# A change to a kernel

A Trainium2 kernel in raw Bass. Each change is traced through the code before it is run; then its result is given, and at the end why.

## The inputs

The reference program's inputs, by name, type and shape:

~~~text
x: float32 [8, 2048, 64]
adj: float32 [8, 2048, 2048]
nodemask: float32 [8, 2048]
L0_gnn_U: float32 [2048, 16]
L0_gnn_w_scale: float32 []
L1_gnn_W0: float32 [64, 128]
L1_gnn_b0: float32 [128]
L1_gnn_W1: float32 [128, 128]
L1_gnn_b1: float32 [128]
L1_gnn_W2: float32 [128, 128]
L1_gnn_b2: float32 [128]
L1_gnn_Wout: float32 [128, 64]
L1_gnn_bout: float32 [64]
L2_gnn_weight: float32 [64, 64]
L2_gnn_bias: float32 [64]
L3_gnn_weight: float32 [64, 64]
L3_gnn_bias: float32 [64]
L3_gnn_gamma: float32 [64]
L3_gnn_beta: float32 [64]
~~~

## The kernel

This version passes the check below. Parts that the changes do not touch are left out, as marked.

~~~python
import concourse.bass as bass
from concourse import mybir
from contextlib import ExitStack
F32 = mybir.dt.float32
F16 = mybir.dt.float16
BF16 = mybir.dt.bfloat16
ALU = mybir.AluOpType
ACT = mybir.ActivationFunctionType
AX = mybir.AxisListType
P = 128
B, N, C, H = 8, 2048, 64, 128
T = N // P
TP = T // 2
W = 512
HALF = T // 2
RING = 4
Q = N // W
TQ = W // P
R = 16
NC_ = T * C
KP = Q // 2
LAYERS = 3
LN_EPS = 1e-5
DEG_EPS = 1e-12
BN_EPS = 1e-5
NORM_FLOOR = 1e-12
def build(nc, x_in, adj, mask_in, ut, wscale, w0, w1, w2, wout, l2w, l3w, b0, b1, b2, bout, l2b, l3b,
          gamma, beta, ident_in, fold_in, pick_in, out):
    ctx = ExitStack()
    with ctx:
        def sb(name, shape, dt=F32):
            return ctx.enter_context(nc.sbuf_tensor(name, shape, dt))
        def sem(name):
            return ctx.enter_context(nc.semaphore(name))
        def sems(name, n):
            return [sem(f"{name}{i}") for i in range(n)]
        y_all = nc.dram_tensor("y_all", (B, P, NC_), F32).ap()
        x3_all = nc.dram_tensor("x3_all", (B, P, NC_), F32).ap()
        at = sb("at", [P, 2, T, N], F16)
        pair = sb("pair", [P, 2, 2, N], F16)
        col_ring = sb("col_ring", [P, Q, TQ, P])
        row_ring = sb("row_ring", [P, Q, W])
# ... lines 43 to 45 left out
        ht = sb("ht", [P, N])
# ... lines 47 to 49 left out
        count = sb("count", [P, B])
# ... lines 51 to 64 left out
        l3ws = sb("l3ws", [P, C])
# ... lines 66 to 81 left out
        tmp = rows[:, :, :].rearrange("p a w -> p (a w)")
        sq = gate[:, :, :].rearrange("p a w -> p (a w)")
        k_slot = pair[:, :, :, :].rearrange("p s h n -> p s (h n)").bitcast(F32)
        acc = ctx.enter_context(nc.psum_tensor("acc", [P, Q, W], F32))
        side = ctx.enter_context(nc.psum_tensor("side", [P, 2, 2, W], F32))
        turn, uu = side[:, :, 0, :], side[:, :, 1, :]
        u_in = sem("u_in")
        consts_in = sem("consts_in")
        const_made = sem("const_made")
        b0_in = sem("b0_in")
        u_step = sem("u_step")
        u_rounded = sem("u_rounded")
        col_in = sems("col_in", Q)
        row_in = sems("row_in", Q)
        x_in_done = sem("x_in_done")
        turned = sems("turned", Q)
        uu_done = sems("uu_done", Q)
        at_hi = sems("at_hi", Q)
        at_lo = sems("at_lo", Q)
        row_used = sems("row_used", Q)
        gated = sems("gated", Q)
        k_done = sems("k_done", Q)
        k_summed = sem("k_summed")
# ... lines 105 to 113 left out
        evac = sem("evac")
        proj = sem("proj")
        y_proj = sem("y_proj")
# ... lines 117 to 178 left out
        EPI = 3
        HC = HALF * C
        def half(ap, h):
            return ap[:, h * HC:(h + 1) * HC]
        def tiles(ap, h):
            return half(ap, h).rearrange("p (t c) -> p t c", c=C)
        def spread(ap, h):
            return ap[:, h * HALF:(h + 1) * HALF].unsqueeze(2).broadcast_to([P, HALF, C])
        def over_tiles(ap, n, w):
            return ap.unsqueeze(1).broadcast_to([P, n, w])
        def at_q(part_, i, q):
            return at[:, part_, bass.ds(i, 1), q * W:(q + 1) * W].rearrange("p a w -> p (a w)")
        def natural(e, h):
            home = acc[:, KP + h, :] if e == 3 else turn[:, h, :]
            return home.rearrange("p (t c) -> p t c", c=C)
# ... lines 194 to 196 left out
        PRODS = KP
        def evacs(b, e, n):
            return b * 4 * KP + e * KP + n
        AGGS = KP + 2 * Q
        def aggs(b, k, n):
            return b * AGGS + (KP + (k - 1) * Q if k else 0) + n
        ORDERS = (None, tuple(q + g * KP for q in range(KP) for g in range(2)), tuple(range(Q)))
        def bank(c):
            return (c + KP) % Q
        HT3 = KP * W
        N_CONSTS = 5 + 8 + 2 + 5 + 1 + 1
        W0_STEP = 8
        U_STEPS = W0_STEP + 3 * 4 + 3
        MEANS, INVERSE, ROOT, NEWTON = [9 * C + k * 2 * T for k in range(4)]
        OPEN = 1
        OPEN_K = 2
        OPEN_L2 = RING
        def start_at_one(eng, *opened):
            for s in opened:
                eng.sem_inc(s, OPEN)
        block = ctx.enter_context(nc.Block())
        @block.sync
        def _(sp):
            def blocks(b, i, col_free, row_free):
                for q in range(Q):
                    for free, count in col_free:
                        sp.wait_ge(free[q], count)
                    sp.dma_start(col_ring[:, q, :, :],
                                 adj[bass.ds(b, 1), q * W:(q + 1) * W, bass.ds(i * P, P)]
                                 .rearrange("a (t p) c -> p (a t) c", p=P)).then_inc(col_in[q], 16)
                    for free, count in row_free:
                        sp.wait_ge(free[q], count)
                    sp.dma_start(row_ring[:, q, :], row_block(b, i, q)).then_inc(row_in[q], 16)
            def row_block(b, i, q):
                return adj[bass.ds(b, 1), bass.ds(i * P, P), q * W:(q + 1) * W].rearrange("a p c -> p (a c)")
            for dst, src in ((ident, ident_in), (w1s, w1), (w2s, w2), (wouts, wout), (mask, mask_in)):
                sp.dma_start(dst[:, :], src).then_inc(consts_in, 16)
            for h in range(2):
                sp.dma_start(w0s[h * C:(h + 1) * C, :], w0).then_inc(consts_in, 16)
                sp.dma_start(fold[h * C:(h + 1) * C, :], fold_in).then_inc(consts_in, 16)
                sp.dma_start(l2ws[h * C:(h + 1) * C, :], l2w).then_inc(consts_in, 16)
                sp.dma_start(l3ws[h * C:(h + 1) * C, :], l3w).then_inc(consts_in, 16)
            for n, v in enumerate((b1, b2)):
                sp.dma_start(bias[:, n, :], v.partition_broadcast(P)).then_inc(consts_in, 16)
            for n, v in enumerate((bout, l2b, l3b, gamma, beta)):
                sp.dma_start(cbias[:, n, :], v.partition_broadcast(P)).then_inc(consts_in, 16)
            sp.dma_start(wsc[:, :], wscale.partition_broadcast(P)).then_inc(consts_in, 16)
            sp.dma_start(w0row, w0[C - 1, :].partition_broadcast(P)).then_inc(consts_in, 16)
            with sp.Fori(0, B) as b:
                sp.wait_ge(l2_used, b * T - RING + 2 + OPEN_L2)
                blocks(b, 0, [], [])
                blocks(b, 1, [(turned, b * T + 1 + OPEN)], [(row_used, b * T + 1 + OPEN)])
                sp.wait_ge(x3_out, (b + 1) * 16)
                sp.wait_ge(x_lo, b * 4 + OPEN)
                sp.dma_start(x[:, :], x_in[bass.ds(b, 1), :, :].rearrange("a p n -> p (a n)")).then_inc(x_in_done, 16)
                with sp.Fori(2, T) as i:
                    blocks(b, i, [(turned, b * T + i + OPEN)], [(row_used, b * T + i + OPEN)])
                for i in range(T):
                    if i < 2:
                        for q in range(Q):
                            sp.wait_ge((row_used, turned)[i][q], (b + 1) * T + OPEN)
                    elif i < RING:
                        sp.wait_ge(agg, aggs(b, i - 1, Q))
                    else:
                        sp.wait_ge(l2_used, b * T + i - RING + 1 + OPEN_L2)
                    sp.dma_start(l2_ring[i % RING], adj[bass.ds(b, 1), i * P:(i + 1) * P, :]
                                 .rearrange("a p c -> p (a c)")).then_inc(l2_in[i % RING], 16)
            yf = at[:, 0, 0:8, :].rearrange("p a n -> p (a n)").bitcast(F32)
            xf = at[:, 0, 8:16, :].rearrange("p a n -> p (a n)").bitcast(F32)
            sp.wait_ge(y_out, 16 * (B + 1))
            sp.wait_ge(x3_out, 16 * (B + 1))
            sp.wait_ge(at_used, B * T + T)
            for b in range(B):
                sp.dma_start(yf[:, b * NC_:(b + 1) * NC_], y_all[b]).then_inc(fy_in[b], 16)
            for b in range(B):
                sp.dma_start(xf[:, b * NC_:(b + 1) * NC_], x3_all[b]).then_inc(fx_in[b], 16)
            for b in range(B):
                sp.wait_ge(z_out, b + 1)
                sp.dma_start(out[b], xf[:, b * NC_:(b + 1) * NC_]).then_inc(f_out, 16)
            sp.wait_ge(f_out, 16 * B)
        @block.tensor
        def _(pe):
            def unit(b, i, q):
                n = b * T + i
                pe.wait_ge(col_in[q], (n + 1) * 16)
                before, more = (q + 2) % Q, int(q >= 2)
                pe.wait_ge(at_lo[before], n + more + OPEN)
                for t in range(TQ):
                    mm = nc.tensor.transpose(turn[:, q % 2, t * P:(t + 1) * P], col_ring[:, q, t, :], ident[:, :])
                mm.then_inc(turned[q], 1)
                pe.wait_ge(gated[before], n + more + OPEN)
                nc.tensor.matmul(uu[:, q % 2, :], ul[:, bass.ds(i * P, P)], ur[:, q * W:(q + 1) * W],
                                 start=True, stop=True).then_inc(uu_done[q], 1)
            def k_pair(n, s, q, first=False, last=False):
                pe.wait_ge(v_done, n + 1)
                for g in range(2):
                    c = (q + g * KP) * W
                    mm = nc.tensor.matmul(acc[g * C:(g + 1) * C, q, :], v[:, s, :], k_slot[:, s, c:c + W],
                                          start=first, stop=last)
                mm.then_inc(k_used[q], 1)
            def project(e, weights, c):
                for t in range(c * TQ, (c + 1) * TQ):
                    mm = nc.tensor.matmul(natural(e, t // HALF)[:, t % HALF, :], ht[:, t * P:(t + 1) * P],
                                          weights, start=True, stop=True)
                if c % 2:
                    mm.then_inc(proj, 1)
            def project_halves(e, b, weights):
                base = HT3 if e == 3 else 0
                for g in range(2):
                    rows_ = slice(g * C, (g + 1) * C)
                    for q in range(KP):
                        pe.wait_ge(evac, evacs(b, e, KP if e == 3 else q + 1))
                        for t in range(TQ):
                            a = base + q * W + t * P
                            mm = nc.tensor.matmul(natural(e, g)[:, q * TQ + t, :], ht[rows_, a:a + P], weights[rows_, :],
                                                  start=True, stop=True)
                    mm.then_inc(y_proj if e == 3 else proj, 1)
            def hidden(b, n):
                q, g = divmod(n, 2)
                rows_ = slice(g * C, (g + 1) * C)
                pe.wait_ge(evac, evacs(b, 1, q + 1))
                nc.tensor.matmul(uu[:, n % 2, :], w0s[rows_, :], ht[rows_, q * W:(q + 1) * W], start=True, stop=True)\
                  .then_inc(hid_mm, 1)
            def messages(b, k, m):
                pe.wait_ge(relu, (b * LAYERS + k - 1) * Q + m + 1)
                n = (b * 2 + k - 1) * Q + m
                if k > 1 or m >= 2:
                    pe.wait_ge(msg_f, n - 1)
                for t in range(TQ):
                    a = (ORDERS[k][m] * TQ + t) * P
                    mm = nc.tensor.matmul(turn[:, m % 2, t * H:(t + 1) * H], ht[:, a:a + P], (w1s, w2s)[k - 1][:, :],
                                          start=True, stop=True)
                mm.then_inc(msg_mm, 1)
            def agg_step(b, k, c, j, start=False, stop=False):
                s = k - 1
                hi = pair[:, s, 0, bass.ds(j * P, P)]
                lo = pair[:, s, 1, bass.ds(j * P, P)]
                out_c = acc[:, bank(c), :]
                nc.tensor.matmul(out_c, hi, at_q(0, j, c), start=start, stop=False)
                nc.tensor.matmul(out_c, hi, at_q(1, j, c), start=False, stop=False)
                return nc.tensor.matmul(out_c, lo, at_q(0, j, c), start=False, stop=stop)
            def aggregate(b, k, c):
                agg_step(b, k, c, 0, start=True)
                with pe.Fori(1, T - 1, 2) as j:
                    agg_step(b, k, c, j)
                    agg_step(b, k, c, j + 1)
                agg_step(b, k, c, T - 1, stop=True).then_inc(agg, 1)
            def aggregate_tiles(b, k, c, g):
                for t in range(TQ):
                    mm = agg_step(b, k, c, ORDERS[k][g] * TQ + t, start=(g + t == 0), stop=(g == Q - 1 and t == TQ - 1))
                if g == Q - 1:
                    mm.then_inc(agg, 1)
            def first_aggregates(b, k, between):
                for g in range(2):
                    pe.wait_ge(msg_lo, (b * 2 + k - 1) * Q + g + 1)
                    aggregate_tiles(b, k, 0, g)
                    for step in between[g]:
                        step()
                for g in range(2):
                    aggregate_tiles(b, k, 1, g)
                for g in range(2, Q):
                    pe.wait_ge(msg_lo, (b * 2 + k - 1) * Q + g + 1)
                    for c in range(2):
                        aggregate_tiles(b, k, c, g)
            def x_pair(i, q, home, first=False, last=False):
                for n, (part_, h) in enumerate(((0, 0), (0, 1), (1, 0))):
                    for g in range(2):
                        c = (q + g * KP) * W
                        mm = nc.tensor.matmul(acc[g * C:(g + 1) * C, home, :], xs[:, i, part_ * C:(part_ + 1) * C],
                                              at[:, h, i, c:c + W], start=(first and n == 0), stop=(last and n == 2))
                return mm
            def x_pairs(q, lo, hi):
                for i in range(lo, hi):
                    mm = x_pair(i, q, q, first=(i == 0), last=(i == T - 1))
                if hi == T:
                    mm.then_inc(agg, 1)
            def row_product(b, i):
                pe.wait_ge(l2_in[i % RING], (b * (T // RING) + i // RING + 1) * 16)
                for q in range(KP):
                    for g in range(2):
                        c = (q + g * KP) * W
                        mm = nc.tensor.matmul(acc[g * C:(g + 1) * C, q, :], x[:, i * C:(i + 1) * C],
                                              l2_ring[i % RING][:, c:c + W], start=(i == 0), stop=(i == T - 1))
                    if i == T - 1 and q == 0:
                        mm.then_inc(prod, 1)
                mm.then_inc(l2_used, 1)
            def at_product(i, q):
                mm = x_pair(i, q, KP + q, first=(i == 0), last=(i == T - 1))
                if q == KP - 1:
                    mm.then_inc(at_used, 1)
                elif i == T - 1:
                    mm.then_inc(prod, 1)
            def add_x(q):
                for n in range(TQ):
                    for part_ in range(2):
                        for g in range(2):
                            t = (q + g * KP) * TQ + n
                            nc.tensor.matmul(acc[g * C:(g + 1) * C, KP + q, n * P:(n + 1) * P],
                                             xs[:, t, part_ * C:(part_ + 1) * C], ident16[:, :], start=False, stop=False)
            def layer_3(b):
                pe.wait_ge(x_lo, b * 4 + 3 + OPEN)
                for i in range(HALF):
                    for q in range(KP):
                        at_product(i, q)
                pe.wait_ge(x_lo, b * 4 + 4 + OPEN)
                for q in range(KP):
                    add_x(q)
                for q in range(KP):
                    for i in range(HALF, T):
                        at_product(i, q)
                project_halves(3, b, l3ws)
            def layers_3_and_0(b):
                pe.wait_ge(e_sum, b * 2 * EPI - 1)
                unit(b, 0, 0)
                pe.wait_ge(x_lo, b * 4 - 1 + OPEN)
                for q in range(KP):
                    at_product(0, q)
                pe.wait_ge(e_sum, b * 2 * EPI)
                unit(b, 0, 1)
                for q in range(KP):
                    at_product(1, q)
                for i in range(T):
# ... lines 419 to 428 left out
                    if i == 1:
                        pe.wait_ge(x_lo, b * 4 + OPEN)
                    if i in (1, 2):
                        add_x(i - 1)
            def two_stripes(b, jj, first=False):
                n = b * T + jj * 2
                if first:
                    k_pair(n - 2, 0, 0, first=True)
                for s in range(2):
                    for q in range(Q):
                        if not (first and s == 0 and q < 2):
                            unit(b, jj * 2 + s, q)
                        if q == 0:
                            k_pair(n + s - 2, s, 1, first=(first and s == 0))
                        elif q == Q - 1:
                            k_pair(n + s - 1, 1 - s, 0)
            def layer_0(b):
                for k in range(2 * Q + 2):
                    unit(b, k // Q, k % Q)
                two_stripes(b, 1, first=True)
                with pe.Fori(2, TP) as jj:
                    two_stripes(b, jj)
            def layers_0_to_2(b, with_y=False):
                n = b * T
                k_pair(n + T - 2, 0, 1)
                for q in range(KP):
                    k_pair(n + T - 1, 1, q, last=True)
                pe.wait_ge(at_lo[3], (b + 1) * T + OPEN)
                project_halves(0, b, fold)
                if with_y:
                    project_halves(3, b - 1, l3ws)
                if type(b) is int and b == 0:
                    pe.wait_ge(u_step, U_STEPS)
                pe.wait_ge(x_lo, b * 4 + 1 + OPEN)
                pe.wait_ge(gated[3], (b + 1) * T + OPEN)
                x_pairs(0, 0, HALF)
                pe.wait_ge(x_lo, b * 4 + 2 + OPEN)
                x_pairs(0, HALF, T)
                x_pairs(1, 0, HALF)
                hidden(b, 0)
                hidden(b, 1)
                x_pairs(1, HALF, HALF + 4)
                messages(b, 1, 0)
                messages(b, 1, 1)
                x_pairs(1, HALF + 4, T)
                if with_y:
                    pe.wait_ge(y_bias, b * 2 + OPEN)
                first_aggregates(b, 1, [[lambda: hidden(b, 2), lambda: hidden(b, 3)],
                                        [lambda: messages(b, 1, 2), lambda: messages(b, 1, 3)]])
                aggregate(b, 1, 2)
                messages(b, 2, 0)
                messages(b, 2, 1)
                aggregate(b, 1, 3)
                messages(b, 2, 2)
                first_aggregates(b, 2, [[lambda: messages(b, 2, 3)], []])
                aggregate(b, 2, 2)
                pe.wait_ge(msg_f, (b + 1) * 2 * Q)
                for c in range(Q):
                    if c == 2:
                        aggregate(b, 2, 3)
                    pe.wait_ge(relu, (b * LAYERS + 2) * Q + c + 1)
                    project(1, wouts[:, :], c)
                for i in range(T):
                    if i % HALF == 0:
                        pe.wait_ge(e_x, b * 2 * EPI + 2 + i // HALF + 1)
                    row_product(b, i)
                project_halves(2, b, l2ws)
            start_at_one(pe, *turned)
            pe.sem_inc(l2_used, OPEN_L2)
            for used in k_used:
                pe.sem_inc(used, OPEN_K)
            pe.sem_inc(at_used, T)
            pe.wait_ge(u_step, W0_STEP - 1)
            pe.wait_ge(const_made, 1)
            layer_0(0)
            pe.wait_ge(b0_in, 32)
            layers_0_to_2(0)
# ... lines 506 to 510 left out
            pe.wait_ge(sums_ready, 1)
            nc.tensor.matmul(acc[:, 0, 0:C + 1], all_ones[:, :], ht[:, 0:C + 1], start=True, stop=True).then_inc(sums_mm, 1)
            pe.wait_ge(sums_ready, 2)
            nc.tensor.matmul(acc[:, 1, 0:C], all_ones[:, :], ht[:, 2 * C:3 * C], start=True, stop=True).then_inc(sums_mm, 1)
        @block.scalar
        def _(act):
            def head(b, i, q):
                n = b * T + i
                act.wait_ge(turned[q], n + 1 + OPEN)
                if q == 0:
                    act.wait_ge(at_used, n + 1)
                nc.scalar.activation(at_q(0, i, q), turn[:, q % 2, :], ACT.Copy).then_inc(at_hi[q], 1)
                act.wait_ge(uu_done[q], n + 1)
                act.wait_ge(k_done[(q + 2) % Q], n + int(q >= 2) + OPEN)
                nc.scalar.activation(gate[:, q % 2, :], uu[:, q % 2, :], ACT.Sigmoid).then_inc(gated[q], 1)
            def k_sum(n, s, q):
                act.wait_ge(k_done[q], n + 1 + OPEN)
                k = k_slot[:, s, q * W:(q + 1) * W]
                nc.scalar.activation(k, k, ACT.Copy, accum_out=part[:, s, q:q + 1]).then_inc(k_summed, 1)
            def pair_of_stripes(b, jj, last, with_y=False):
                for s in range(2):
                    i = jj * 2 + s
                    head(b, i, 1)
                    head(b, i, 2)
                    if with_y:
                        evacuate(b - 1, 3, s)
                    k_sum(b * T + i, s, 0)
                    head(b, i, 3)
                    if not (last and s == 1):
                        head(b, i + 1, 0)
                    k_sum(b * T + i, s, 2)
            def squares(b, e, h):
                act.wait_ge(e_sum, b * 2 * EPI + 2 * e + h + 1)
                nc.scalar.activation(half(sq, h), half(tmp, h), ACT.Square).then_inc(e_sq, 1)
            def root(b, e, h):
                r = slice(h * HALF, (h + 1) * HALF)
                act.wait_ge(e_inverse, b * 2 * EPI + 2 * e + h + 1)
                nc.scalar.activation(rstd[:, 1, r], rstd[:, 0, r], ACT.Sqrt).then_inc(e_rstd, 1)
            def x_high(b, e, h):
                keep = C - 1 if e == 0 else C
                act.wait_ge(e_x, b * 2 * EPI + 2 * e + h + 1)
                nc.scalar.activation(xs[:, h * HALF:(h + 1) * HALF, 0:keep], tiles(x, h)[:, :, 0:keep], ACT.Copy)\
                  .then_inc(x_hi, 1)
            def norm_steps(b, e, h):
                squares(b, e, h)
                root(b, e, h)
                if e != 1:
                    x_high(b, e, h)
            def evacuate(b, e, c):
# ... lines 560 to 563 left out
                elif e == 2:
                    if c == 0:
                        act.wait_ge(prod, b * PRODS + 1)
                    else:
                        act.wait_ge(l2_used, (b + 1) * T + OPEN_L2)
                elif c == 0:
                    act.wait_ge(prod, (b + 1) * PRODS)
                else:
                    act.wait_ge(at_used, (b + 2) * T)
                to, home = (HT3, KP + c) if e == 3 else (0, c)
                nc.scalar.activation(ht[:, to + c * W:to + (c + 1) * W], acc[:, home, :], ACT.Copy).then_inc(evac, 1)
            def rectify(b, k, m):
                c = ORDERS[1][m] if k == 0 else m
                if k == 0:
                    act.wait_ge(hid_mm, b * Q + (m | 1) + 1)
                else:
                    act.wait_ge(agg, aggs(b, k, m + 1))
                nc.scalar.activation(ht[:, c * W:(c + 1) * W], uu[:, m % 2, :] if k == 0 else acc[:, bank(c), :],
                                     ACT.Relu).then_inc(relu, 1)
            def message_high(b, k, m):
                c = ORDERS[k][m]
                act.wait_ge(msg_f, (b * 2 + k - 1) * Q + m + 1)
                nc.scalar.activation(pair[:, k - 1, 0, c * W:(c + 1) * W], rows[:, m % 2, :], ACT.Copy).then_inc(msg_hi, 1)
            def stats(b):
                act.wait_ge(y_diff, b + 1)
                nc.scalar.activation(sq, sq, ACT.Square).then_inc(y_diff2, 1)
            def y_norm(b):
                for h in range(2):
                    act.wait_ge(y_bias, b * 2 + h + 1 + OPEN)
                    nc.scalar.activation(half(tmp, h), half(y, h), ACT.Square).then_inc(y_sq, 1)
            def y_store(b):
                act.wait_ge(y_done, b * 2 + 2)
                act.dma_start(y_all[bass.ds(b, 1), :, :].rearrange("a p n -> p (a n)"), y[:, :]).then_inc(y_out, 16)
            def layers_0_to_2(b, with_stats=False):
                if with_stats:
                    nc.scalar.activation(warm[:, :], ones[:, 0:1], ACT.Sigmoid)
                    head(b, 0, 0)
                    with act.Fori(0, TP - 1) as jj:
                        pair_of_stripes(b, jj, False)
                else:
                    with act.Fori(2, TP - 1) as jj:
                        pair_of_stripes(b, jj, False)
                pair_of_stripes(b, TP - 1, True, with_y=with_stats)
                nc.scalar.activation(warm[:, :], ones[:, 0:1], ACT.Sqrt)
                for c in range(KP):
                    evacuate(b, 0, c)
                for h in range(2):
                    norm_steps(b, 0, h)
                if with_stats:
                    y_norm(b - 1)
                for c in range(0, Q, 2):
                    evacuate(b, 1, c // 2)
                    rectify(b, 0, c)
                    rectify(b, 0, c + 1)
                    message_high(b, 1, c)
                    message_high(b, 1, c + 1)
                rectify(b, 1, 0)
                rectify(b, 1, 1)
                if with_stats:
                    y_store(b - 1)
                    stats(b - 1)
                rectify(b, 1, 2)
                message_high(b, 2, 0)
                message_high(b, 2, 1)
                rectify(b, 1, 3)
                message_high(b, 2, 2)
                message_high(b, 2, 3)
                rectify(b, 2, 0)
                rectify(b, 2, 1)
                norm_steps(b, 1, 0)
                rectify(b, 2, 2)
                rectify(b, 2, 3)
                norm_steps(b, 1, 1)
                for c in range(KP):
                    evacuate(b, 2, c)
                for h in range(2):
                    norm_steps(b, 2, h)
                act.dma_start(x3_all[bass.ds(b, 1), :, :].rearrange("a p n -> p (a n)"), x[:, :]).then_inc(x3_out, 16)
            def layer_3(b):
                for c in range(KP):
                    evacuate(b, 3, c)
                y_norm(b)
                y_store(b)
# ... lines 647 to 650 left out
            for g in range(P // R):
                act.dma_start(ht[g * R:(g + 1) * R, :], ut).then_inc(u_in, 16)
            for lr in range(2):
                act.wait_ge(u_step, 4 + lr)
                nc.scalar.activation(rounded[lr], k_slot[:, lr, :], ACT.Copy).then_inc(u_rounded, 1)
            act.wait_ge(consts_in, N_CONSTS * 16)
            nc.scalar.activation(ident16[:, :], ident[:, :], ACT.Copy).then_inc(const_made, 1)
            head(0, 0, 0)
            pair_of_stripes(0, 0, True)
            act.wait_ge(u_step, W0_STEP)
            for h in range(2):
                act.dma_start(w0s[(h + 1) * C - 1:(h + 1) * C, :], b0.rearrange("(a h) -> a h", a=1)).then_inc(b0_in, 16)
# ... lines 663 to 671 left out
            act.wait_ge(var_inverse, 1)
            nc.scalar.activation(ht[:, 4 * C:5 * C], ht[:, 3 * C:4 * C], ACT.Sqrt).then_inc(var_root, 1)
            def z_squares(b):
                act.wait_ge(z_centred, b + 1)
                nc.scalar.activation(sqf[:, b * NC_:(b + 1) * NC_], xf[:, b * NC_:(b + 1) * NC_], ACT.Square)\
                  .then_inc(z_sq, 1)
# ... lines 678 to 681 left out
                act.wait_ge(z_inverse, b + 1)
                w = b % 2 * T
                nc.scalar.activation(ht[:, ROOT + w:ROOT + w + T], ht[:, INVERSE + w:INVERSE + w + T], ACT.Sqrt)\
                  .then_inc(z_root, 1)
        @block.vector
        def _(dve):
            def unit(b, jj, s, q, first=False):
                i = jj * 2 + s
                n = b * T + i
                dve.wait_ge(row_in[q], (n + 1) * 16)
                dve.wait_ge(at_hi[q], n + 1)
                if first and q == 0:
                    dve.wait_ge(l2_used, b * T - 1 + s + OPEN_L2)
                dve.wait_ge(k_used[q % KP], n - 1 + OPEN_K)
                k = k_slot[:, s, q * W:(q + 1) * W]
                nc.vector.tensor_tensor(k, row_ring[:, q, :], turn[:, q % 2, :], ALU.add).then_inc(row_used[q], 1)
                nc.vector.tensor_tensor(at_q(1, i, q), turn[:, q % 2, :], at_q(0, i, q), ALU.subtract)\
                  .then_inc(at_lo[q], 1)
                if q % 2:
                    dve.wait_ge(row_used[q], n + 1 + OPEN)
                    dve.wait_ge(gated[q], n + 1 + OPEN)
                    nc.vector.scalar_tensor_tensor(k, k, 1.0, gate[:, 1, :], ALU.mult, ALU.mult,
                                                   accum_out=part[:, s, q:q + 1]).then_inc(k_done[q], 1)
            def degree(n, s):
                for q in (1, 3):
                    dve.wait_ge(k_done[q], n + 1 + OPEN)
                dve.wait_ge(k_summed, (n + 1) * 2)
                nc.vector.tensor_reduce(deg[:, s, 0:1], part[:, s, :], AX.X, ALU.add).then_inc(deg_sum, 1)
                dve.wait_ge(deg_sum, n + 1)
                nc.vector.tensor_scalar(deg[:, s, 1:2], deg[:, s, 0:1], 0.5, DEG_EPS, ALU.mult, ALU.max)\
                  .then_inc(deg_done, 1)
            u = [0]
            def u_next(ins):
                u[0] += 1
                ins.then_inc(u_step, 1)
                dve.wait_ge(u_step, u[0])
            def mean_x(b):
                dve.wait_ge(x_in_done, (b + 1) * 16)
                nc.vector.tensor_reduce(mean[:, :], x[:, :].rearrange("p (t c) -> p t c", c=C), AX.X, ALU.add)\
                  .then_inc(cent_sum, 1)
                dve.wait_ge(cent_sum, b + 1)
                nc.vector.tensor_scalar(mean[:, :], mean[:, :], -1.0 / C, None, ALU.mult).then_inc(cent_mean, 1)
            def norm(b, e):
                nth = b * 2 * EPI + 2 * e + 1
                def scaled(h):
                    dve.wait_ge(proj, b * 2 * EPI + 2 * e + h + 1)
                    if e == 0:
                        nc.vector.tensor_tensor(tiles(tmp, h), natural(e, h), spread(wd, h), ALU.mult).then_inc(e_scaled, 1)
                    elif e == 1:
                        m = mask[:, bass.ds(b * T + h * HALF, HALF)].unsqueeze(2).broadcast_to([P, HALF, C])
                        nc.vector.tensor_tensor(tiles(tmp, h), natural(e, h), m, ALU.mult).then_inc(e_scaled, 1)
                def summed(h):
                    if e < 2:
                        dve.wait_ge(e_scaled, b * 4 + 2 * e + h + 1)
                    if e == 0:
                        dve.wait_ge(cent_x, b + 1)
                    elif h == 0:
                        dve.wait_ge(res_done, b * 2 + e)
                    nc.vector.tensor_tensor(half(tmp, h), half(tmp, h) if e < 2 else turn[:, h, :],
                                            half(x if e < 2 else xs32, h), ALU.add).then_inc(e_sum, 1)
                def variance(h):
                    r = rstd[:, 0, h * HALF:(h + 1) * HALF]
                    dve.wait_ge(e_sq, nth + h)
                    nc.vector.tensor_reduce(r, tiles(sq, h), AX.X, ALU.add).then_inc(e_var, 1)
                    dve.wait_ge(e_var, nth + h)
                    nc.vector.tensor_scalar(r, r, 1.0 / C, LN_EPS, ALU.mult, ALU.add).then_inc(e_veps, 1)
                    dve.wait_ge(e_veps, nth + h)
                    nc.vector.reciprocal(r, r).then_inc(e_inverse, 1)
                def deviation(h):
                    root = rstd[:, 1, h * HALF:(h + 1) * HALF]
                    other = mean[:, h * HALF:(h + 1) * HALF]
                    dve.wait_ge(e_rstd, nth + h)
                    step = 3 * (nth + h - 1)
                    nc.vector.reciprocal(other, root).then_inc(e_newton, 1)
                    dve.wait_ge(e_newton, step + 1)
                    nc.vector.tensor_tensor(other, other, rstd[:, 0, h * HALF:(h + 1) * HALF], ALU.mult).then_inc(e_newton, 1)
                    dve.wait_ge(e_newton, step + 2)
                    nc.vector.tensor_tensor(root, root, other, ALU.add).then_inc(e_newton, 1)
                def normed(h):
                    dve.wait_ge(e_newton, 3 * (nth + h))
                    nc.vector.scalar_tensor_tensor(tiles(x, h), tiles(tmp, h), 0.5, spread(rstd[:, 1, :], h), ALU.mult,
                                                   ALU.mult).then_inc(e_x, 1)
                def low(h):
                    keep = C - 1 if e == 0 else C
                    s = slice(h * HALF, (h + 1) * HALF)
                    if e == 0:
                        nc.vector.memset(xs[:, s, C - 1:C], 1.0)
                        nc.vector.memset(xs[:, s, P - 1:P], 0.0)
                    dve.wait_ge(x_hi, b * 4 + e + h + 1)
                    nc.vector.tensor_tensor(xs[:, s, C:C + keep], tiles(x, h)[:, :, 0:keep], xs[:, s, 0:keep],
                                            ALU.subtract).then_inc(x_lo, 1)
# ... lines 773 to 789 left out
            def message(b, k, m):
                n = (b * 2 + k - 1) * Q + m
                dve.wait_ge(msg_mm, n + 1)
                nc.vector.tensor_tensor(rows[:, m % 2, :].rearrange("p (t h) -> p t h", h=H),
                                        turn[:, m % 2, :].rearrange("p (t h) -> p t h", h=H),
                                        over_tiles(bias[:, k - 1, :], TQ, H), ALU.add).then_inc(msg_f, 1)
                dve.wait_ge(msg_f, n + 1)
                dve.wait_ge(msg_hi, n + 1)
                c = ORDERS[k][m]
                cols = slice(c * W, (c + 1) * W)
                nc.vector.tensor_tensor(pair[:, k - 1, 1, cols], rows[:, m % 2, :], pair[:, k - 1, 0, cols],
                                        ALU.subtract).then_inc(msg_lo, 1)
            def stripe(b, jj, s, first=False, start=False):
                unit(b, jj, s, 0, first=first)
                if not start:
                    degree(b * T + jj * 2 + s - 1, 1 - s)
                for q in range(1, Q):
                    unit(b, jj, s, q)
            def y_sums(b):
                dve.wait_ge(y_masked, b + 1)
                sums = y_sum[:, bass.ds(b * C, C)]
                nc.vector.tensor_reduce(sums, sq.rearrange("p (t c) -> p c t", c=C), AX.X, ALU.add).then_inc(y_summed, 1)
                dve.wait_ge(y_summed, b + 1)
                nc.vector.scalar_tensor_tensor(y_mean, sums, -1.0, over[:, bass.ds(b, 1)].broadcast_to([P, C]),
                                               ALU.mult, ALU.mult).then_inc(y_shift, 1)
            def y_squares(b):
                sq_tiles = sq.rearrange("p (t c) -> p t c", c=C)
                dve.wait_ge(y_diff2, b + 1)
                nc.vector.tensor_tensor(sq_tiles, sq_tiles, mask[:, bass.ds(b * T, T)].unsqueeze(2).broadcast_to([P, T, C]),
                                        ALU.mult).then_inc(y_diff2m, 1)
                dve.wait_ge(y_diff2m, b + 1)
                nc.vector.tensor_reduce(y_sqs[:, bass.ds(b * C, C)], sq.rearrange("p (t c) -> p c t", c=C), AX.X, ALU.add)\
                  .then_inc(y_stats, 1)
            def finish_weights():
                for w in (wouts[:, :], l2ws[:, :], cbias[:, 0, :], cbias[:, 1, :]):
                    u_next(nc.vector.tensor_reduce(csum[:, 0:1], w, AX.X, ALU.add))
                    u_next(nc.vector.tensor_scalar(csum[:, 1:2], csum[:, 0:1], -1.0 / C, None, ALU.mult))
                    u_next(nc.vector.tensor_scalar(w, w, csum[:, 1:2], None, ALU.add))
                u_next(nc.vector.tensor_reduce(count[:, :], mask[:, :].rearrange("p (b t) -> p b t", t=T), AX.X, ALU.add))
                u_next(nc.vector.tensor_scalar(over[:, :], count[:, :], 1.0, None, ALU.max))
                u_next(nc.vector.reciprocal(over[:, :], over[:, :]))
                assert u[0] == U_STEPS
            def layers_0_to_2(b, with_stats=False):
                for s in range(2):
                    stripe(b, 0, s, first=True, start=(s == 0))
                mean_x(b)
                with dve.Fori(1, TP) as jj:
                    for s in range(2):
                        stripe(b, jj, s)
                degree((b + 1) * T - 1, 1)
                if type(b) is int and b == 0:
                    finish_weights()
                dve.wait_ge(v_done, (b + 1) * T)
                nc.vector.tensor_scalar(wd[:, :], d[:, :], wsc[:, :], 0.5, ALU.mult, ALU.mult).then_inc(wd_done, 1)
                dve.wait_ge(wd_done, b + 1)
                dve.wait_ge(cent_mean, b + 1)
                for h in range(2):
                    ins = nc.vector.tensor_tensor(tiles(x, h), tiles(x, h), spread(mean, h), ALU.add)
                ins.then_inc(cent_x, 1)
                norm(b, 0)
                if with_stats:
                    y_norm(b - 1)
                for c in range(Q):
                    message(b, 1, c)
                if with_stats:
                    y_sums(b - 1)
                for c in range(Q):
                    message(b, 2, c)
                if with_stats:
                    y_squares(b - 1)
                norm(b, 1)
                norm(b, 2)
            def y_norm(b):
                for h in range(2):
                    dve.wait_ge(y_proj, b * 2 + h + 1)
                    if h == 0:
                        dve.wait_ge(y_out, (b + 1) * 16)
                    nc.vector.tensor_tensor(tiles(y, h), natural(3, h), over_tiles(cbias[:, 2, :], HALF, C),
                                            ALU.add).then_inc(y_bias, 1)
                for h in range(2):
                    r = rstd[:, 0, h * HALF:(h + 1) * HALF]
                    dve.wait_ge(y_sq, b * 2 + h + 1)
                    nc.vector.tensor_reduce(r, tiles(tmp, h), AX.X, ALU.add).then_inc(y_var, 1)
                    dve.wait_ge(y_var, b * 2 + h + 1)
                    nc.vector.tensor_scalar(r, r, NORM_FLOOR ** 2, None, ALU.max).then_inc(y_floor, 1)
                for h in range(2):
                    dve.wait_ge(y_rstd, b * 2 + h + 1)
                    nc.vector.tensor_tensor(tiles(y, h), tiles(y, h), spread(rstd[:, 1, :], h), ALU.mult)\
                      .then_inc(y_done, 1)
# ... lines 879 to 904 left out
            def link(ins):
                step[0] += 1
                ins.then_inc(f_dve, 1)
                dve.wait_ge(f_dve, step[0])
            def by_graph(ap):
                return ap.rearrange("p (b c) -> p b c", c=C)
            def over_channels(ap):
                return ap.unsqueeze(2).broadcast_to([P, B, C])
# ... lines 913 to 915 left out
            link(nc.vector.tensor_reduce(ht[:, 0:C], y_sum[:, :].rearrange("p (b c) -> p c b", c=C), AX.X, ALU.add))
            nc.vector.tensor_reduce(ht[:, C:C + 1], count[:, :], AX.X, ALU.add).then_inc(sums_ready, 1)
            link(nc.vector.tensor_tensor(by_graph(means), by_graph(y_sum[:, :]), over_channels(over[:, :]), ALU.mult))
            link(nc.vector.tensor_tensor(by_graph(other), by_graph(means), over_channels(count[:, :]), ALU.mult))
# ... lines 920 to 945 left out
            def graph(ap, b):
                return ap[:, b * NC_:(b + 1) * NC_]
            def graph_tiles(ap, b):
                return graph(ap, b).rearrange("p (t c) -> p t c", c=C)
            def z_scale(b):
                dve.wait_ge(fy_in[b], 16)
                nc.vector.tensor_tensor(graph_tiles(yf, b), graph_tiles(yf, b), over_tiles(scale, T, C), ALU.mult)\
                  .then_inc(z_scaled, 1)
            def z_residual(b):
                m = ht[:, MEANS + b % 2 * T:MEANS + (b % 2 + 1) * T]
                dve.wait_ge(fx_in[b], 16)
                dve.wait_ge(z_masked, b + 1)
                nc.vector.scalar_tensor_tensor(graph(xf, b), graph(yf, b), 0.0, graph(xf, b), ALU.max, ALU.add)\
                  .then_inc(z_step, 1)
                dve.wait_ge(z_step, 2 * b + 1)
                nc.vector.tensor_reduce(m, graph_tiles(xf, b), AX.X, ALU.add).then_inc(z_step, 1)
                dve.wait_ge(z_step, 2 * b + 2)
                nc.vector.tensor_scalar(m, m, -1.0 / C, None, ALU.mult).then_inc(z_mean, 1)
            def z_deviation(b):
                r = ht[:, INVERSE + b % 2 * T:INVERSE + (b % 2 + 1) * T]
                dve.wait_ge(z_sq, b + 1)
                nc.vector.tensor_reduce(r, graph_tiles(sqf, b), AX.X, ALU.add).then_inc(z_var, 1)
                dve.wait_ge(z_var, 2 * b + 1)
                nc.vector.tensor_scalar(r, r, 1.0 / C, LN_EPS, ALU.mult, ALU.add).then_inc(z_var, 1)
                dve.wait_ge(z_var, 2 * b + 2)
                nc.vector.reciprocal(r, r).then_inc(z_inverse, 1)
# ... lines 972 to 997 left out
            def k_even(n, s, q):
                pool.wait_ge(row_used[q], n + 1 + OPEN)
                pool.wait_ge(gated[q], n + 1 + OPEN)
                k = k_slot[:, s, q * W:(q + 1) * W]
                nc.gpsimd.tensor_tensor(k, k, gate[:, 0, :], ALU.mult).then_inc(k_done[q], 1)
            start_at_one(pool, k_done[0], k_done[2])
            pool.wait_ge(u_step, 2)
            def scaled(b, jj, s):
                n = b * T + jj * 2 + s
                di = d[:, bass.ds(jj * 2 + s, 1)]
                pool.wait_ge(deg_done, n + 1)
                nc.gpsimd.tensor_tensor(di, deg[:, s, 1:2], half_neg[:, 0:1], ALU.pow).then_inc(d_done, 1)
                pool.wait_ge(d_done, n + 1)
                pool.wait_ge(x_in_done, (b + 1) * 16)
                pool.wait_ge(k_used[KP - 1], n - 1 + OPEN_K)
                nc.gpsimd.tensor_tensor(v[:, s, :], x[:, bass.ds((jj * 2 + s) * C, C)],
                                        di.broadcast_to([P, C]), ALU.mult).then_inc(v_done, 1)
            def stripe(b, jj, s, start=False):
                n = b * T + jj * 2 + s
                k_even(n, s, 0)
                if not start:
                    scaled(b, jj - 1 + s, 1 - s)
                k_even(n, s, 2)
# ... lines 1021 to 1033 left out
            def spread_mask(b):
                return mask[:, bass.ds(b * T, T)].unsqueeze(2).broadcast_to([P, T, C])
            sq_tiles = sq.rearrange("p (t c) -> p t c", c=C)
            y_tiles = y[:, :].rearrange("p (t c) -> p t c", c=C)
            def stats(b):
                pool.wait_ge(y_done, b * 2 + 2)
                nc.gpsimd.tensor_tensor(sq_tiles, y_tiles, spread_mask(b), ALU.mult).then_inc(y_masked, 1)
                pool.wait_ge(y_shift, b + 1)
                nc.gpsimd.tensor_tensor(sq_tiles, y_tiles, over_tiles(y_mean, T, C), ALU.add).then_inc(y_diff, 1)
            def y_norm(b):
                for h in range(2):
                    r = slice(h * HALF, (h + 1) * HALF)
                    pool.wait_ge(y_floor, b * 2 + h + 1)
                    nc.gpsimd.tensor_tensor(rstd[:, 1, r], rstd[:, 0, r], half_neg[:, :], ALU.pow).then_inc(y_rstd, 1)
            def layers_0_to_2(b, with_stats=False):
                for s in range(2):
                    stripe(b, 0, s, start=(s == 0))
                with pool.Fori(1, TP) as jj:
                    for s in range(2):
                        stripe(b, jj, s)
                scaled(b, TP - 1, 1)
                if type(b) is int and b == 0:
                    pool.wait_ge(u_step, U_STEPS)
                residual(b, 1)
                if with_stats:
                    y_norm(b - 1)
                    stats(b - 1)
                residual(b, 2)
# ... lines 1062 to 1081 left out
def kernel(x, adj, nodemask, L0_gnn_U, L0_gnn_w_scale, L1_gnn_W0, L1_gnn_b0, L1_gnn_W1, L1_gnn_b1, L1_gnn_W2,
# ... lines 1083 to 1095 left out
    def a(v):
        return np.ascontiguousarray(np.asarray(v))
# ... lines 1098 to 1110 left out
    args = {n: nc.dram_tensor(n, v.shape, mybir.dt.from_np(v.dtype), kind="ExternalInput").ap()
            for n, v in arrays.items()}
    out = nc.dram_tensor("out", (B, P, NC_), F32, kind="ExternalOutput").ap()
# ... lines 1114 to 1118 left out
~~~

## The check

Each version is built for the chip and then run in the instruction-level simulator with its race detector on. The run must end, and the outputs must be finite and agree with the reference within bounds. A version can fail by a data race, a semaphore race, a deadlock, NaN or inf, wrong values, a read of memory that it has not written, or a refusal by the build. The simulator fills memory that was never written with NaN and refuses most reads of bytes that still belong to an earlier tile.

## Change 1, to the kernel above

~~~diff
--- before.py
+++ after.py
@@ -203,7 +203,8 @@
         ORDERS = (None, tuple(q + g * KP for q in range(KP) for g in range(2)), tuple(range(Q)))
         def bank(c):
             return (c + KP) % Q
-        HT3 = KP * W
+        def row_slot(s):
+            return ht[:, :] if s else row_ring[:, :, :].rearrange("p q w -> p (q w)")
         N_CONSTS = 5 + 8 + 2 + 5 + 1 + 1
         W0_STEP = 8
         U_STEPS = W0_STEP + 3 * 4 + 3
@@ -217,18 +218,24 @@
         block = ctx.enter_context(nc.Block())
         @block.sync
         def _(sp):
-            def blocks(b, i, col_free, row_free):
+            def col_block(b, i, q):
+                sp.dma_start(col_ring[:, q, :, :],
+                             adj[bass.ds(b, 1), q * W:(q + 1) * W, bass.ds(i * P, P)]
+                             .rearrange("a (t p) c -> p (a t) c", p=P)).then_inc(col_in[q], 16)
+            def row_half(b, i, s, g):
+                sp.dma_start(row_slot(s)[:, g * 2 * W:(g + 1) * 2 * W],
+                             adj[bass.ds(b, 1), bass.ds(i * P, P), g * 2 * W:(g + 1) * 2 * W]
+                             .rearrange("a p c -> p (a c)")).then_inc(row_in[s * KP + g], 16)
+            def blocks(b, i, s, rows_wait=True):
+                n = b * T + i
                 for q in range(Q):
-                    for free, count in col_free:
-                        sp.wait_ge(free[q], count)
-                    sp.dma_start(col_ring[:, q, :, :],
-                                 adj[bass.ds(b, 1), q * W:(q + 1) * W, bass.ds(i * P, P)]
-                                 .rearrange("a (t p) c -> p (a t) c", p=P)).then_inc(col_in[q], 16)
-                    for free, count in row_free:
-                        sp.wait_ge(free[q], count)
-                    sp.dma_start(row_ring[:, q, :], row_block(b, i, q)).then_inc(row_in[q], 16)
-            def row_block(b, i, q):
-                return adj[bass.ds(b, 1), bass.ds(i * P, P), q * W:(q + 1) * W].rearrange("a p c -> p (a c)")
+                    sp.wait_ge(turned[q], n + OPEN)
+                    col_block(b, i, q)
+                    if q % 2 == 0:
+                        if rows_wait:
+                            for k in (q, q + 1):
+                                sp.wait_ge(row_used[k], n - 1 + OPEN)
+                        row_half(b, i, s, q // 2)
             for dst, src in ((ident, ident_in), (w1s, w1), (w2s, w2), (wouts, wout), (mask, mask_in)):
                 sp.dma_start(dst[:, :], src).then_inc(consts_in, 16)
             for h in range(2):
@@ -244,13 +251,19 @@
             sp.dma_start(w0row, w0[C - 1, :].partition_broadcast(P)).then_inc(consts_in, 16)
             with sp.Fori(0, B) as b:
                 sp.wait_ge(l2_used, b * T - RING + 2 + OPEN_L2)
-                blocks(b, 0, [], [])
-                blocks(b, 1, [(turned, b * T + 1 + OPEN)], [(row_used, b * T + 1 + OPEN)])
+                for q in range(Q):
+                    col_block(b, 0, q)
+                    if q % 2 == 0:
+                        row_half(b, 0, 0, q // 2)
+                sp.wait_ge(proj, b * 2 * EPI + OPEN)
+                sp.wait_ge(u_step, W0_STEP - 1)
+                blocks(b, 1, 1, rows_wait=False)
                 sp.wait_ge(x3_out, (b + 1) * 16)
                 sp.wait_ge(x_lo, b * 4 + OPEN)
                 sp.dma_start(x[:, :], x_in[bass.ds(b, 1), :, :].rearrange("a p n -> p (a n)")).then_inc(x_in_done, 16)
-                with sp.Fori(2, T) as i:
-                    blocks(b, i, [(turned, b * T + i + OPEN)], [(row_used, b * T + i + OPEN)])
+                with sp.Fori(1, TP) as jj:
+                    for s in range(2):
+                        blocks(b, jj * 2 + s, s)
                 for i in range(T):
                     if i < 2:
                         for q in range(Q):
@@ -301,14 +314,14 @@
                 if c % 2:
                     mm.then_inc(proj, 1)
             def project_halves(e, b, weights):
-                base = HT3 if e == 3 else 0
+                src = tmp if e == 3 else ht
                 for g in range(2):
                     rows_ = slice(g * C, (g + 1) * C)
                     for q in range(KP):
                         pe.wait_ge(evac, evacs(b, e, KP if e == 3 else q + 1))
                         for t in range(TQ):
-                            a = base + q * W + t * P
-                            mm = nc.tensor.matmul(natural(e, g)[:, q * TQ + t, :], ht[rows_, a:a + P], weights[rows_, :],
+                            a = q * W + t * P
+                            mm = nc.tensor.matmul(natural(e, g)[:, q * TQ + t, :], src[rows_, a:a + P], weights[rows_, :],
                                                   start=True, stop=True)
                     mm.then_inc(y_proj if e == 3 else proj, 1)
             def hidden(b, n):
@@ -451,12 +464,12 @@
             def layers_0_to_2(b, with_y=False):
                 n = b * T
                 k_pair(n + T - 2, 0, 1)
+                if with_y:
+                    project_halves(3, b - 1, l3ws)
                 for q in range(KP):
                     k_pair(n + T - 1, 1, q, last=True)
                 pe.wait_ge(at_lo[3], (b + 1) * T + OPEN)
                 project_halves(0, b, fold)
-                if with_y:
-                    project_halves(3, b - 1, l3ws)
                 if type(b) is int and b == 0:
                     pe.wait_ge(u_step, U_STEPS)
                 pe.wait_ge(x_lo, b * 4 + 1 + OPEN)
@@ -493,7 +506,7 @@
                         pe.wait_ge(e_x, b * 2 * EPI + 2 + i // HALF + 1)
                     row_product(b, i)
                 project_halves(2, b, l2ws)
-            start_at_one(pe, *turned)
+            start_at_one(pe, *turned, proj)
             pe.sem_inc(l2_used, OPEN_L2)
             for used in k_used:
                 pe.sem_inc(used, OPEN_K)
@@ -570,8 +583,8 @@
                     act.wait_ge(prod, (b + 1) * PRODS)
                 else:
                     act.wait_ge(at_used, (b + 2) * T)
-                to, home = (HT3, KP + c) if e == 3 else (0, c)
-                nc.scalar.activation(ht[:, to + c * W:to + (c + 1) * W], acc[:, home, :], ACT.Copy).then_inc(evac, 1)
+                dst, home = (tmp, KP + c) if e == 3 else (ht, c)
+                nc.scalar.activation(dst[:, c * W:(c + 1) * W], acc[:, home, :], ACT.Copy).then_inc(evac, 1)
             def rectify(b, k, m):
                 c = ORDERS[1][m] if k == 0 else m
                 if k == 0:
@@ -688,13 +701,13 @@
             def unit(b, jj, s, q, first=False):
                 i = jj * 2 + s
                 n = b * T + i
-                dve.wait_ge(row_in[q], (n + 1) * 16)
+                dve.wait_ge(row_in[s * KP + q // 2], (b * TP + jj + 1) * 16)
                 dve.wait_ge(at_hi[q], n + 1)
                 if first and q == 0:
                     dve.wait_ge(l2_used, b * T - 1 + s + OPEN_L2)
                 dve.wait_ge(k_used[q % KP], n - 1 + OPEN_K)
                 k = k_slot[:, s, q * W:(q + 1) * W]
-                nc.vector.tensor_tensor(k, row_ring[:, q, :], turn[:, q % 2, :], ALU.add).then_inc(row_used[q], 1)
+                nc.vector.tensor_tensor(k, row_slot(s)[:, q * W:(q + 1) * W], turn[:, q % 2, :], ALU.add).then_inc(row_used[q], 1)
                 nc.vector.tensor_tensor(at_q(1, i, q), turn[:, q % 2, :], at_q(0, i, q), ALU.subtract)\
                   .then_inc(at_lo[q], 1)
                 if q % 2:
@@ -724,7 +737,7 @@
             def norm(b, e):
                 nth = b * 2 * EPI + 2 * e + 1
                 def scaled(h):
-                    dve.wait_ge(proj, b * 2 * EPI + 2 * e + h + 1)
+                    dve.wait_ge(proj, b * 2 * EPI + 2 * e + h + 1 + OPEN)
                     if e == 0:
                         nc.vector.tensor_tensor(tiles(tmp, h), natural(e, h), spread(wd, h), ALU.mult).then_inc(e_scaled, 1)
                     elif e == 1:
@@ -861,7 +874,7 @@
                 norm(b, 2)
             def y_norm(b):
                 for h in range(2):
-                    dve.wait_ge(y_proj, b * 2 + h + 1)
+                    dve.wait_ge(y_proj, b * 2 + 2)
                     if h == 0:
                         dve.wait_ge(y_out, (b + 1) * 16)
                     nc.vector.tensor_tensor(tiles(y, h), natural(3, h), over_tiles(cbias[:, 2, :], HALF, C),
~~~

### Trace

1. Hunks in order.
 - `HT3` goes; `row_slot(s)` is `row_ring` flattened (s=0) or `ht` (s=1).
 - sync: `blocks` is split into `col_block` and `row_half`. Row loads become 1024-column halves on `row_in[s*KP+g]`.
 - sync loop: new waits on `proj` and `u_step`; stripe 1 has `rows_wait=False`; the Fori is over pairs.
 - `project_halves`: source for e=3 is `tmp`.
 - tensor `layers_0_to_2`: `project_halves(3, b-1)` moves ahead of the last `k_pair`s and of `project_halves(0)`.
 - `proj` is opened at 1.
 - `evacuate`: e=3 writes `tmp`.
 - vector: row wait and source change, `proj` waits gain `OPEN`, and `y_norm` waits for `y_proj` b*2+2.

2. Constants: T=16, TP=8, Q=4, KP=2, W=512, HALF=8, C=64. `ht` is [P, 2048], and flattened `row_ring` is 4*512=2048 columns. `tmp` is halved into 2*HC=1024 columns, which equals the KP*W=1024 that e=3 writes. No allocation grows.

3. Row semaphore counts. Each `row_in[s*KP+g]` receives one DMA per pair: 8 per graph, 128 in value. Vector waits `(b*TP + jj + 1) * 16`. At b=0, stripe 0, that is 16 on row_in[0] and row_in[1]. Stripe 1 gives 16 on [2] and [3]. Stripe 15 (jj=7) gives 128. For b=1, stripe 0 gives 144. Units q=0,1 read columns 0..1023, which is half g=0; q=2,3 read g=1. These match.

4. Can two DMAs on one row semaphore overlap, so that a wait is met by mixed increments? Stripe n's load waits `row_used[k], n - 1 + OPEN`, meaning n-1 real increments, stripes 0..n-2. Stripe n-2 is the previous user of that slot, and vector did that add only after the full count. For n=2 this means one real increment, stripe 0. For n=3 it means two, stripe 1. Across graphs, stripe 0 follows the sync loop's own `row_used` wait at `(b+1)*T + OPEN` (i=0), and stripe 1 follows it too. There is one DMA in flight per semaphore.

5. Is `row_ring` free for stripe 0 of the next graph? The layer-2 loader's i=0 waits on `row_used` and i=1 on `turned`, so the first two ring slots stand for the row and column rings. The `l2_used` wait b*T-2+OPEN_L2 covers rows 12 and 13, the last users of slots 0 and 1. This wait stays ahead of the stripe 0 loads.

6. Is `ht` free when stripe 1 lands? Real `proj` increments per graph are two from `project_halves(0)`, two from `project` (c=1,3) and two from `project_halves(2)`: six, equal to 2*EPI. The wait `b * 2 * EPI + OPEN` therefore means that every projection of graph b-1 that counts on `proj` is done. `ht` writers before that (`evacuate` e=0,1,2 and `rectify`) feed PE reads through `evac` and `relu`, and all those PE reads precede the final projection. The Trainium skill states that matmuls start and complete in program order, so the last `proj` increment covers them. The former e=3 use of the upper half is gone.

7. First graph: `ht` holds `ut` from the scalar queue's DMAs. The sync wait is `u_step >= W0_STEP - 1` = 7. PE starts the `ul`/`ur` products at that same count, so the U preparation is complete there. The vector lines that read `ht` are left out; scalar rounds from `k_slot` after steps 4 and 5. `proj` starts at 1, satisfying b=0.

8. Who writes `ht` after stripe 15 while vector may still read it? `evacuate(b,0,c)` writes columns 0..1023, then `rectify` writes up to 2047. The e=0 wait line is left out. Printed order around it: scalar's `k_sum(.,1,0)` and `k_sum(.,1,2)` wait for Pool's `k_done[0]`, `[2]`, which follow `row_used`. The finished accumulator needs the last `k_pair`, hence `v_done`, hence `degree`, which waits `k_done[1]` and `[3]`. Any wait for the finished accumulator covers all four reads.

9. Is `tmp` free when `evacuate(b-1,3,s)` writes it in the last pair? Its last users are norm(b-1,2): scalar's `squares` and vector's `normed`. Scalar's `x_high(b-1,2,h)` waits `e_x` for both halves, earlier in scalar's stream. Messages finished before that. The printed layer-0 code does not touch `rows`.

10. Next writer of `tmp` after PE reads it: vector `scaled(0)` of norm(b,0) waits `proj` 6b+1+OPEN, the first half of `project_halves(0,b)`. PE issues that after `project_halves(3,b-1)`, so the e=3 reads have completed. Without the move they would not be covered.
 In the last graph, scalar's `y_norm` squares into `half(tmp,h)` after `y_bias`. Vector increments `y_bias` only after `y_proj` reaches 2b+2, so both projection halves have read `tmp` by then. In both cases that closes the reuse.

11. Does the moved `project_halves(3,b-1)` deadlock PE? It waits `evac` at (b-1)*8+6+2=8b. Scalar's two evacuations sit after head(15,2) at the latest and need `prod` >= 2b and `at_used` >= (b+1)*16, both raised by PE's earlier layer-3 products. Head(15,1) and head(15,2) need units (15,1) and (15,2), issued by PE before this point, plus `k_done[3]` and `k_done[0]`. Vector's unit 15 needs 14 real `k_used`, from stripes 0..13, which PE has already issued. Nothing scalar needs there lies behind PE's wait.

12. PSUM: `project_halves(3)` writes acc banks 2 and 3 after both are evacuated. The open K groups are in banks 0 and 1, so `start=True` clears bits elsewhere. `project_halves(0)` writes `turn` after `at_lo[3]`, as before. PE still waits `y_bias` before aggregates reuse banks 2 and 3.

13. Sync deadlock. Graph b's stripe 1 waits on the final projection of b-1, whose layer-2 rows sync has already queued. PE reaches stripe 0 of graph b only after that projection anyway. In the middle, at n=8, col q=1 comes after `row_used[1]` for stripe 6. Vector's unit (6,1) needs `k_used[1]` through stripe 4, and PE issues that pair after unit(6,0). No cycle.

14. Remaining `proj` consumers: `norm.scaled` has +OPEN for e=0,1,2, giving 6b+2 up to 6b+7, and 6b+7 equals the sync wait for b+1. Parts of `evacuate`, `residual` and `layers_3_and_0` are left out, and the diff changes no `proj` wait there. Operands are legal: vector adds one SBUF and one PSUM input, PE reads SBUF `tmp`, and scalar writes SBUF.

15. Forecast: no fault follows from the printed lines. The riskiest new access is the stripe-1 DMA into `ht` with no row wait, closed by `sp.wait_ge(proj, b * 2 * EPI + OPEN)` and, for b=0, by the `u_step` wait. The rest of the doubt is in unseen `ht` or `rows` aliases. A pass is expected.

Verdict before the run: it passes the check (chance of passing: 84 in 100).

### Result

The version passed the check. It also gave the right result on a Trainium2 chip.

## Why change 1 passed

A near version failed with a semaphore race:

~~~text
SemaphoreRace: SP (I-126) increments semaphore 110:row_in0 from 16 to 32 and is not ordered after DVE (I-4634)'s wait for it >= 16, which can be met by SP (I-89) (incremented it to 16) and also by this update: on hardware the wait may pass after either.
~~~

From that version to this one:

~~~diff
--- before.py
+++ after.py
@@ -93,5 +93,5 @@
         u_rounded = sem("u_rounded")
         col_in = sems("col_in", Q)
-        row_in = sems("row_in", KP)
+        row_in = sems("row_in", Q)
         x_in_done = sem("x_in_done")
         turned = sems("turned", Q)
@@ -226,5 +226,5 @@
                 sp.dma_start(row_slot(s)[:, g * 2 * W:(g + 1) * 2 * W],
                              adj[bass.ds(b, 1), bass.ds(i * P, P), g * 2 * W:(g + 1) * 2 * W]
-                             .rearrange("a p c -> p (a c)")).then_inc(row_in[g], 16)
+                             .rearrange("a p c -> p (a c)")).then_inc(row_in[s * KP + g], 16)
             def blocks(b, i, s, rows_wait=True):
                 n = b * T + i
@@ -256,5 +256,5 @@
                     if q % 2 == 0:
                         row_half(b, 0, 0, q // 2)
-                sp.wait_ge(proj, b * 2 * EPI)
+                sp.wait_ge(proj, b * 2 * EPI + OPEN)
                 sp.wait_ge(u_step, W0_STEP - 1)
                 blocks(b, 1, 1, rows_wait=False)
@@ -507,5 +507,5 @@
                     row_product(b, i)
                 project_halves(2, b, l2ws)
-            start_at_one(pe, *turned)
+            start_at_one(pe, *turned, proj)
             pe.sem_inc(l2_used, OPEN_L2)
             for used in k_used:
@@ -702,5 +702,5 @@
                 i = jj * 2 + s
                 n = b * T + i
-                dve.wait_ge(row_in[q // 2], (n + 1) * 16)
+                dve.wait_ge(row_in[s * KP + q // 2], (b * TP + jj + 1) * 16)
                 dve.wait_ge(at_hi[q], n + 1)
                 if first and q == 0:
@@ -738,5 +738,5 @@
                 nth = b * 2 * EPI + 2 * e + 1
                 def scaled(h):
-                    dve.wait_ge(proj, b * 2 * EPI + 2 * e + h + 1)
+                    dve.wait_ge(proj, b * 2 * EPI + 2 * e + h + 1 + OPEN)
                     if e == 0:
                         nc.vector.tensor_tensor(tiles(tmp, h), natural(e, h), spread(wd, h), ALU.mult).then_inc(e_scaled, 1)
@@ -875,5 +875,5 @@
             def y_norm(b):
                 for h in range(2):
-                    dve.wait_ge(y_proj, b * 2 + h + 1)
+                    dve.wait_ge(y_proj, b * 2 + 2)
                     if h == 0:
                         dve.wait_ge(y_out, (b + 1) * 16)
~~~

The easiest thing to break was the arrival count of the row loads. Stripe 1 is loaded with `rows_wait=False`, and later loads wait for `row_used[k]` only up to `n - 1 + OPEN`, so loads of two successive stripes can be in flight together.

The near version counted both on `row_in[g]`, and vector waited `(n + 1) * 16`. In the message, SP I-126 raises `row_in0` from 16 to 32 with no order after DVE I-4634's wait for 16. I-89 is likely stripe 0's half load and I-126 stripe 1's. `turned[q]` orders stripe 1's load after transposes only, not after vector's wait.

The passing version counts on `row_in[s * KP + g]`, with four semaphores, and waits `(b * TP + jj + 1) * 16`. Stripe 2 shares a semaphore with stripe 0 and starts only after `row_used` shows one real increment for both quarters. Vector makes those after its own arrival wait. Between graphs, the layer-2 loader's wait for `(b + 1) * T + OPEN` does the same.

The deciding rule is in the message and in the Trainium skill's DMA page: DMAs in flight on one semaphore can fill each other's count, so a wait for only part of their total does not show which load has landed; here each in-flight slot gets its own. The near version was not run on a chip.

The trace in hindsight. The forecast was right. Step 4 decided it: for n=2 one real `row_used` increment is required, for n=3 two, so each row semaphore has one load in flight. Step 3's counts of 16, 128 and 144 recount correctly. 

Step 15 ranks the unwaited stripe-1 load into `ht` as riskiest. Its bytes were one risk; the near run shows its count was another, which step 4 had closed.

Step 8 rests on the left-out e=0 wait in `evacuate`, step 11 partly on left-out lines of `layers_3_and_0`, and step 7 on unseen vector reads of `ht`. The pass settles those doubts for the simulator, and the chip run gave the right result.

To carry over. When a change gives DMA loads a second buffer and lets the next load start before the previous one is consumed, check that each slot counts on its own semaphore. Check also that a reload of that slot waits for an increment its consumer makes after its arrival wait.
